# Exchange of the expert-output and transposed-token buffers' homes, and earlier building of the first source one-hots on VectorE

A Trainium2 kernel in raw Bass, reviewed for correctness before it was run.

## The reference

~~~python
import numpy as np
import jax
import jax.numpy as jnp
def _softmax(x, axis=-1):
    return jax.nn.softmax(x, axis=axis)
def _gelu(x):
    return jax.nn.gelu(x, approximate=True)
def _silu(x):
    return jax.nn.silu(x)
def _sigmoid(x):
    return jax.nn.sigmoid(x)
def _layernorm(x, axis=-1, eps=1e-05):
    m = jnp.mean(x, axis=axis, keepdims=True)
    v = jnp.var(x, axis=axis, keepdims=True)
    return (x - m) / jnp.sqrt(v + eps)
def _scatter_add(tgt, idx, src, axis=0):
    return tgt.at[idx].add(src)
def _segment_sum(src, seg, n):
    return jax.ops.segment_sum(src, seg, n)
kernel_name = 'mk_gnn_ffn_d1_gnn_r8_598445'
def setup_inputs(seed: int=0):
    np.random.seed(seed)
    _w = jnp.asarray
    def _rec_inputs():
        import jax
        import jax.numpy as jnp
        _gk = jax.random.key(seed)
        x = -0.0002117 + 1 * jax.random.normal(jax.random.fold_in(_gk, 1), (6250, 256), jnp.float32)
        _s = jax.random.randint(jax.random.fold_in(_gk, 2), (50000,), 0, 6250, jnp.int32)
        _d = jax.random.randint(jax.random.fold_in(_gk, 3), (50000,), 0, 6250, jnp.int32)
        _loop = jnp.arange(6250, dtype=jnp.int32)
        src = jnp.concatenate([_s, _d, _loop])
        dst = jnp.concatenate([_d, _s, _loop])
        _o = jnp.argsort(dst, stable=True)
        src = src[_o]
        dst = dst[_o]
        return (x, src, dst)
    x, src, dst = _rec_inputs()
    def _L0_gnn_setup():
        import jax, jax.numpy as jnp
        import numpy as np
        N_NODES = 12500
        CHANNELS = 256
        REDUCTION = 4
        K = 2
        N_EDGES = 400000
        def _gcn_conv(x, edge_index, W, b):
            N = x.shape[0]
            loop = jnp.arange(N, dtype=edge_index.dtype)
            src = jnp.concatenate([edge_index[0], loop])
            dst = jnp.concatenate([edge_index[1], loop])
            deg = jax.ops.segment_sum(jnp.ones_like(dst, dtype=x.dtype), dst, num_segments=N)
            dis = jnp.where(deg > 0, jax.lax.rsqrt(deg), 0.0)
            norm = dis[src] * dis[dst]
            h = x @ W
            agg = jax.ops.segment_sum(h[src] * norm[:, None], dst, num_segments=N)
            return agg + b
        key = jax.random.key(seed)
        k1, k2, k3, k4 = jax.random.split(key, 4)
        hid = CHANNELS // REDUCTION
        x = jax.random.normal(k1, (N_NODES, CHANNELS), dtype=jnp.float32)
        edge_index = jax.random.randint(k2, (2, N_EDGES), 0, N_NODES, dtype=jnp.int64)
        W1 = jax.random.normal(k3, (CHANNELS, hid), dtype=jnp.float32) / np.sqrt(CHANNELS)
        b1 = jnp.zeros((hid,), dtype=jnp.float32)
        W2 = jax.random.normal(k4, (hid, 2 * K * CHANNELS), dtype=jnp.float32) / np.sqrt(hid)
        b2 = jnp.zeros((2 * K * CHANNELS,), dtype=jnp.float32)
        return {'x': x, 'edge_index': edge_index, 'W1': W1, 'b1': b1, 'W2': W2, 'b2': b2}
    _L0_gnn_all = _L0_gnn_setup()
    _L0_gnn_in = {k: v for k, v in _L0_gnn_all.items() if k in ('W1', 'b1', 'W2', 'b2')}
    del _L0_gnn_all
    def _L0_ffn_setup():
        import jax, jax.numpy as jnp
        import numpy as np
        B, S, H, F, E, K = (8, 512, 256, 512, 16, 2)
        EPS = 1e-05
        key = jax.random.key(seed)
        ks = jax.random.split(key, 9)
        sc = 0.02
        return {'x': jax.random.normal(ks[0], (B, S, H), dtype=jnp.float32), 'gate_w': jax.random.normal(ks[1], (H, E), dtype=jnp.float32) * sc, 'gate_b': jnp.zeros((E,), dtype=jnp.float32), 'w1': jax.random.normal(ks[2], (E, H, F), dtype=jnp.float32) * sc, 'b1': jnp.zeros((E, F), dtype=jnp.float32), 'w2': jax.random.normal(ks[3], (E, F, H), dtype=jnp.float32) * sc, 'b2': jnp.zeros((E, H), dtype=jnp.float32), 'gamma': jnp.ones((H,), dtype=jnp.float32), 'beta': jnp.zeros((H,), dtype=jnp.float32)}
    _L0_ffn_all = _L0_ffn_setup()
    _L0_ffn_in = {k: v for k, v in _L0_ffn_all.items() if k in ('gate_w', 'gate_b', 'w1', 'b1', 'w2', 'b2', 'gamma', 'beta')}
    del _L0_ffn_all
    return {'x': x, 'src': src, 'dst': dst, 'L0_gnn_W1': _L0_gnn_in['W1'], 'L0_gnn_b1': _L0_gnn_in['b1'], 'L0_gnn_W2': _L0_gnn_in['W2'], 'L0_gnn_b2': _L0_gnn_in['b2'], 'L0_ffn_gate_w': _L0_ffn_in['gate_w'], 'L0_ffn_gate_b': _L0_ffn_in['gate_b'], 'L0_ffn_w1': _L0_ffn_in['w1'], 'L0_ffn_b1': _L0_ffn_in['b1'], 'L0_ffn_w2': _L0_ffn_in['w2'], 'L0_ffn_b2': _L0_ffn_in['b2'], 'L0_ffn_gamma': _L0_ffn_in['gamma'], 'L0_ffn_beta': _L0_ffn_in['beta']}
def reference(x, src, dst, L0_gnn_W1, L0_gnn_b1, L0_gnn_W2, L0_gnn_b2, L0_ffn_gate_w, L0_ffn_gate_b, L0_ffn_w1, L0_ffn_b1, L0_ffn_w2, L0_ffn_b2, L0_ffn_gamma, L0_ffn_beta):
    import jax
    import jax.numpy as jnp
    def _L0_gnn_ref(x, edge_index, W1, b1, W2, b2):
        import jax, jax.numpy as jnp
        import numpy as np
        N_NODES = 12500
        CHANNELS = 256
        REDUCTION = 4
        K = 2
        N_EDGES = 400000
        def _gcn_conv(x, edge_index, W, b):
            N = x.shape[0]
            loop = jnp.arange(N, dtype=edge_index.dtype)
            src = jnp.concatenate([edge_index[0], loop])
            dst = jnp.concatenate([edge_index[1], loop])
            deg = jax.ops.segment_sum(jnp.ones_like(dst, dtype=x.dtype), dst, num_segments=N)
            dis = jnp.where(deg > 0, jax.lax.rsqrt(deg), 0.0)
            norm = dis[src] * dis[dst]
            h = x @ W
            agg = jax.ops.segment_sum(h[src] * norm[:, None], dst, num_segments=N)
            return agg + b
        k = K
        C = x.shape[1]
        theta = _gcn_conv(x, edge_index, W1, b1)
        theta = jax.nn.relu(jnp.mean(theta, axis=0))
        theta = theta @ W2 + b2
        theta = 2.0 * jax.nn.sigmoid(theta) - 1.0
        lambdas = jnp.array([1.0] * k + [0.5] * k, dtype=x.dtype)
        init_v = jnp.array([1.0] + [0.0] * (2 * k - 1), dtype=x.dtype)
        coefs = theta.reshape(C, 2 * k) * lambdas + init_v
        out = x[:, :, None] * coefs[None, :, :k] + coefs[None, :, k:]
        return jnp.max(out, axis=-1)
    def _L0_ffn_ref(x, gate_w, gate_b, w1, b1, w2, b2, gamma, beta):
        import jax, jax.numpy as jnp
        import numpy as np
        B, S, H, F, E, K = (8, 512, 256, 512, 16, 2)
        EPS = 1e-05
        gate_logits = x @ gate_w + gate_b
        topk_vals, topk_idx = jax.lax.top_k(gate_logits, K)
        topk_w = jax.nn.softmax(topk_vals, axis=-1)
        h = jax.nn.relu(jnp.einsum('bsh,ehf->bsef', x, w1) + b1)
        expert_out = jnp.einsum('bsef,efh->bseh', h, w2) + b2
        sel = jnp.take_along_axis(expert_out, topk_idx[:, :, :, None], axis=2)
        moe = jnp.sum(topk_w[..., None] * sel, axis=2)
        y = x + moe
        mu = jnp.mean(y, axis=-1, keepdims=True)
        var = jnp.var(y, axis=-1, keepdims=True)
        return (y - mu) / jnp.sqrt(var + EPS) * gamma + beta
    edge_index = jnp.stack([src, dst])
    x = x + _L0_gnn_ref(_layernorm(x, axis=-1), edge_index, L0_gnn_W1, L0_gnn_b1, L0_gnn_W2, L0_gnn_b2)
    x = x + _L0_ffn_ref(_layernorm(x, axis=-1)[None], L0_ffn_gate_w, L0_ffn_gate_b, L0_ffn_w1, L0_ffn_b1, L0_ffn_w2, L0_ffn_b2, L0_ffn_gamma, L0_ffn_beta)[0]
    return x
_drawn_inputs = setup_inputs
def setup_inputs(seed=0):
    import zlib
    import numpy as np
    out = dict(_drawn_inputs(seed))
    spreads = {'L0_gnn_b1': (0.0, 0.325),
     'L0_gnn_b2': (0.0, 0.1),
     'L0_ffn_gate_b': (0.0, 0.297),
     'L0_ffn_b1': (0.0, 0.8),
     'L0_ffn_b2': (0.0, 0.279),
     'L0_ffn_gamma': (1.0, 0.2),
     'L0_ffn_beta': (0.0, 0.1)}
    factors = {'L0_gnn_W1': 8.0}
    for name, (base, spread) in spreads.items():
        noise = np.random.default_rng([zlib.crc32(name.encode()), seed]).standard_normal(out[name].shape)
        drawn = base * np.exp(spread * noise) if base else spread * noise
        out[name] = jnp.asarray(drawn.astype(out[name].dtype))
    for name, factor in factors.items():
        out[name] = (out[name] * factor).astype(out[name].dtype)
    return out
~~~

## The kernel before

This version passed the check below.

Parts that the change does not touch are left out, as marked.

~~~python
import concourse.bass as bass
from concourse import mybir
from contextlib import ExitStack
P = 128
N, C = 6250, 256
EDGES = 106250
HID = 64
E, F = 16, 512
NT = -(-N // P)
LAST = N - (NT - 1) * P
EPS = 1e-5
EC = EDGES // P
ETAIL = EDGES - EC * P
GC = 32
NCH = 832
NG = NCH // GC
LO_BITS = 7
PAD_SRC = 8191
LOD, KA, KB = 98, 8, 8
HD = KA * KB
KT = LOD + KA + KB
DIV_MUL, DIV_SHIFT = 10700, 20
PAD_DST = LOD * (HD + 4)
LAG = 8
BLK = -(-NCH // P)
GT = 7
NGT = NT // GT
DG, _t = [], 0
for _n in (4, 5, 6, 7, 7, 7, 7, 6):
    DG.append((_t, _n))
    _t += _n
NDG = len(DG)
CH, GCH, T2 = [], [], [0]
for _g, (_t, _n) in enumerate(DG):
    GCH.append([])
    for _j, _m in ((0, _n),) if _n <= 4 else ((0, _n // 2), (_n // 2, _n - _n // 2)):
        GCH[-1].append(len(CH))
        CH.append((_g, _j, _m))
    T2.append(T2[-1] + -(-_n // 2))
FG, _t = [], 0
for _n in (1, 4, 6, 8, 8, 8, 8, 4, 2):
    FG.append((_t, _n))
    _t += _n
FADD = (3, 4, 5)
NFG, FT = len(FG), max(n for _, n in FG)
YBUFS, SBUFS = 4, 3
CAP = 6400
MT = (2 * N + E * (P - 1)) // P
XROWS = E * CAP
WCOLS = 2 * C * F // P
W2COLS = C * F // P
W1BUFS = 4
XW = C + 5
XBUFS, OBUFS, HBUFS = 4, 11, 14
SOON, SOON_G, SOLO = 13, 3, 11
XNBUFS = 3
X_AT = E * WCOLS * 4 - 2 * GT * C * 4
TRASH = 2 * NT * P
assert MT <= P and N + P <= CAP
assert sum(n for _, n in DG[:SOON_G + 1]) * 2 * P - E * (P - 1) >= SOON * P and SOON <= E and SOON_G < NDG - 1
assert all((n * DIV_MUL) >> DIV_SHIFT == n // LOD for n in range(PAD_DST + 1)) and HD * LOD == NT * P >= N
assert NG * GC == NCH and NG % 2 == 0 and NGT * GT == NT and sum(n for _, n in DG) == sum(n for _, n in FG) == NT
def build(nc, x, src, dst, gW1, gb1, gW2, gb2, gate_w, gate_b, w1, b1, w2, b2, gamma, beta, out):
    fp32, bf16, fp16 = mybir.dt.float32, mybir.dt.bfloat16, mybir.dt.float16
    i32, u32 = mybir.dt.int32, mybir.dt.uint32
    ALU = mybir.AluOpType
    ACT = mybir.ActivationFunctionType
    AX = mybir.AxisListType
    ds = bass.ds
    ctx = ExitStack()
    with ctx:
        def sb(name, shape, dt):
            return ctx.enter_context(nc.sbuf_tensor(name, shape, dt))
        def sem(name):
            return ctx.enter_context(nc.semaphore(name))
        key_rows = nc.dram_tensor("key_rows", (3, NCH, P), fp16, kind="Internal").ap()
        dis_lin = nc.dram_tensor("dis_lin", (NT * P,), fp32, kind="Internal").ap()
        xs = nc.dram_tensor("xs", (XROWS + P, XW), fp32, kind="Internal").ap()
        ys = nc.dram_tensor("ys", (TRASH + MT * P, C), fp32, kind="Internal").ap()
        W = sb("W", [P, E * WCOLS], fp32)
        XH = sb("XH", [P, NT, C], fp32)
        RB = 14336
        R = sb("R", [P, RB // 4], fp32)
        def carve(base, start):
            at = [start]
            def take(dims, dt):
# ... lines 87 to 94 left out
                at[0] += n
                if len(dims) == 2:
                    v = v.rearrange("p (a b) -> p a b", a=dims[0])
                elif len(dims) == 3:
                    v = v.rearrange("p (a b c) -> p a b c", a=dims[0], b=dims[1])
                elif len(dims) == 4:
                    v = v.rearrange("p (a b c d) -> p a b c d", a=dims[0], b=dims[1], c=dims[2])
                return v
            return take, at
        EARLY = 4
        EARLY_W2 = EARLY * WCOLS // W2COLS
        take, at = carve(W, EARLY * WCOLS * 4)
        iota2 = take([P, 2], bf16)
        oh_lo = [take([GC // 2, P, 2], bf16) for _ in range(2)]
        oh_hi = [take([GC // 2, HD, 2], bf16) for _ in range(2)]
        oh_t = take([2, GC * P], fp16)
        keys = take([2, GC * P], fp16)
# ... lines 112 to 128 left out
        masked = take([3, 8 * P], fp16)
        assert at[0] <= X_AT
        take, at = carve(W, ints)
        dst_i = take([NCH], i32)
# ... lines 133 to 135 left out
        rowsT = take([3, BLK, P], fp16)
        assert at[0] <= X_AT
        take, at = carve(R, 0)
        dlo = take([NCH], bf16)
        dhi = take([NCH], bf16)
        slo = take([NCH], bf16)
        shi = take([NCH], bf16)
        da = take([NCH], bf16)
        db = take([NCH], bf16)
# ... lines 145 to 149 left out
        nmean = take([NT], fp32)
        assert at[0] <= RB
        D_AT = E * W2COLS * 4 + W1BUFS * 2 * F * 4
        take, at = carve(W, D_AT)
        xn = take([XNBUFS, GT, XW], fp32)
        xnT = take([GT, 2, P], fp32)
        bra0 = take([2, 4, P], fp32)
        O_last = take([C], fp32)
        assert at[0] <= X_AT
        take, at = carve(W, X_AT)
        x_in = take([2, GT, C], fp32)
# ... lines 161 to 163 left out
        beta_bc = take([C], fp32)
        assert at[0] <= E * WCOLS * 4
        take, at = carve(W, X_AT)
        gW2_rows = take([4 * C], fp32)
        take, at = carve(R, 0)
        zrows = take([XW], fp32)
        bra1 = take([2, 4, P], fp32)
        brb = [take([2, 4, P], fp32) for _ in range(2)]
        bra = [bra0, bra1]
        assert at[0] <= RB
        take, at = carve(R, XW * 4)
        X3 = take([XBUFS, XW], fp32)
        XT3 = take([2, 2, P], fp32)
        HT3 = take([2, 4, P], fp32)
        ratio = take([XBUFS], fp32)
        denom = take([XBUFS], fp32)
        share = take([XBUFS], fp32)
        first = take([XBUFS], fp32)
        weight = take([XBUFS], fp32)
        home = take([HBUFS], i32)
        O_more = [take([C], fp32) for _ in range(2)]
        assert at[0] <= RB
        take, at = carve(W, D_AT + 4 * XNBUFS * GT * XW)
        O3 = [take([C], fp32) for _ in range(OBUFS - 4)] + [O_last] + O_more
        assert at[0] <= D_AT + 4 * (XNBUFS * GT * XW + GT * 2 * P)
        XB_U = (NDG - 3) % XNBUFS
        take, at = carve(W, D_AT + 4 * XB_U * GT * XW)
        XB3 = take([XBUFS, 4, C // 4], fp32)
        assert at[0] <= D_AT + 4 * (XB_U + 1) * GT * XW
        take, at = carve(W, E * W2COLS * 4)
        b2_bc = take([E, C], fp32)
        assert at[0] <= D_AT
        take, at = carve(W, 0)
        y_two = [take([FT, 2, C], fp32) for _ in range(YBUFS)]
        y_hat = [take([FT, C], fp32) for _ in range(2)]
        scaled = [take([FT, C], fp32) for _ in range(SBUFS)]
        st4 = take([FT, 6], fp32)
        mv4 = take([2, FT, 2], fp32)
        ve4 = take([2, FT], fp32)
        sd4 = take([2, FT], fp32)
        rs4 = take([2, FT], fp32)
        nm4 = take([2, FT], fp32)
        assert at[0] <= X_AT
        ident = sb("ident", [P, P], fp32)
        identb = sb("identb", [P, P], bf16)
        upper = sb("upper", [P, P], bf16)
# ... lines 210 to 218 left out
        gW2_sb = gW2_all[0:HID, :]
        take, at = carve(gW2_all, 0)
        Z1 = take([2, C], fp32)
        Z3 = take([2, C], fp32)
        assert at[0] <= 4 * C * 4
        take, at = carve(gW2_all, 0)
        fin_k = take([SOON, E], fp32)
        posk = take([SOON], fp32)
        assert at[0] <= 4 * C * 4
        gb2_col = sb("gb2_col", [P, 2, 4], fp32)
        zcol = sb("zcol", [P, 2, 4], fp32)
        coef = sb("coef", [P, 2, 4], fp32)
        warm = sb("warm", [P, 2], fp32)
        b1T = sb("b1T", [P, E, 4], fp32)
        b1_rows = sb("b1_rows", [E * 4, P], fp32)
        nmr = sb("nmr", [P, NT], fp32)
        rstd = sb("rstd", [P, NT], fp32)
        vrows = sb("vrows", [P, C], fp32)
        O3.append(vrows[:, :])
        assert len(O3) == OBUFS
        ones1 = sb("ones1", [P, 1], fp32)
        sd = sb("sd", [P, NT], fp32)
        dis = sb("dis", [P, NT], fp32)
        tmpa = sb("tmpa", [P, NT], fp32)
        table = sb("table", [P, 2 * HD], fp16)
        sel = sb("sel", [P, 2], fp16)
        keyp = sb("keyp", [P, 1], fp32)
        wts = sb("wts", [P, NT], fp32)
        vcol = sb("vcol", [P, 2], fp32)
        th = sb("th", [HID, 1], fp32)
        mv2 = sb("mv2", [P, GT, 2], fp32)
        st2 = sb("st2", [P, GT, 6], fp32)
        logit = sb("logit", [P, GT, E], fp32)
        top = sb("top", [P, GT, 8], fp32)
        topi = sb("topi", [P, GT, 8], u32)
        SLOT = sb("SLOT", [P, NT, 2], fp32)
        oh = sb("oh", [P, 2, GT, E], fp32)
        cnt_in = sb("cnt_in", [P, GT + 1, E], bf16)
# ... lines 257 to 278 left out
        PS = ctx.enter_context(nc.psum_tensor("PS", [P, 8, 512], fp32))
# ... lines 280 to 323 left out
        dst_split = sem("dst_split")
        src_split = sem("src_split")
        rows_turned = sem("rows_turned")
        rows_copied = sem("rows_copied")
        rows_stored = sem("rows_stored")
        key_in = [sem("key_in0"), sem("key_in1")]
        deg_onehots = sem("deg_onehots")
        deg_free = sem("deg_free")
        src_hot = sem("src_hot")
        deg_copied = sem("deg_copied")
        deg_turned = sem("deg_turned")
# ... lines 335 to 347 left out
        g_copied = sem("g_copied")
        weighted_ready = sem("weighted_ready")
        scattered = sem("scattered")
        acc_done = sem("acc_done")
# ... lines 352 to 370 left out
        B_DEG, B_ACC, B_G, B_ROWS, B_DIS, B_R = 0, 0, 1, 2, 3, 4
        N_CONSTS = 17
        N_TABLES = 3
        NSLOT = 4 * NG
# ... lines 375 to 384 left out
        xn_ready = sem("xn_ready")
        xn_sent = [sem(f"xn_sent{b}") for b in range(XNBUFS)]
        turned2 = sem("turned2")
        turned2_read = sem("turned2_read")
# ... lines 389 to 402 left out
        def x_loads(g):
            return 16 * (g // 2 + 1) + (16 if g == NDG - 1 else 0)
        def sends(g):
            return 16 * 2 * sum(DG[h][1] for h in range(g % XNBUFS, g + 1, XNBUFS))
        TA = [PS[:, 2 * u:2 * u + 2, :].rearrange("p b c -> p (b c)").rearrange("p (j k m) -> p j k m", k=2, m=P) for u in range(2)]
        AT = [PS[:, 5, 2 * P:3 * P]] * (NDG - 1) + [PS[:, 7, 2 * P:3 * P]]
        TB = PS[:, 4:6, :].rearrange("p b c -> p (b c)").rearrange("p (t c) -> p t c", c=C)
        x3_in = [sem(f"x3_in{b}") for b in range(XBUFS)]
        ROWS_IN = 16 * 5
# ... lines 412 to 456 left out
        with nc.Block() as block:
            @block.gpsimd
            def _(pool):
# ... lines 460 to 493 left out
                const(pool.affine_select(out=rowmask[:, :], in_=rowmask[:, :], compare_op=ALU.is_gt, fill=0.0,
                                         base=LAST, pattern=[[0, 1]], channel_multiplier=-1))
                assert made[0] == N_CONSTS
                link = linker(pool, pool_step)
                pool.iota(colA, pattern=[[1, KA], [0, KB]], base=0, channel_multiplier=0,
# ... lines 499 to 530 left out
                def scatter(g, j):
                    rows = LAST if DG[g][0] + j == NT - 1 else P
                    for k in range(2):
                        nc.gpsimd.indirect_dma_start(
                            out=xs[:, :], out_offset=bass.IndirectOffsetOnAxis(ap=slot_i[0:rows, g % XNBUFS, j, k:k + 1], axis=0),
                            in_=xn[0:rows, g % XNBUFS, j, :], in_offset=None).then_inc(xn_sent[g % XNBUFS], 16)
                def send(t):
                    h, o = t % HBUFS, t % OBUFS
                    pool.wait_ge(o_ready, t + 1)
                    nc.gpsimd.indirect_dma_start(
                        out=ys[:, :], out_offset=bass.IndirectOffsetOnAxis(ap=home[:, h:h + 1], axis=0),
                        in_=O3[o], in_offset=None).then_inc(o_sent[o], 16)
                for g in range(NDG - 1):
                    pool.wait_ge(slots_ready, g + 1)
# ... lines 545 to 554 left out
                for t in range(MT):
                    if 12 <= t < 12 + NT:
                        add_beta(t - 12)
                    send(t)
                pool.wait_ge(base_stored, 16 * len(FADD))
                for g in FADD:
                    t, n = FG[g]
# ... lines 562 to 565 left out
            def _(sp):
# ... lines 567 to 602 left out
                sp.wait_ge(gW2_turned, 1)
                for g in range(2, NG):
                    sp.wait_ge(oht_ready, g - 1)
                    load_keys(g)
                    if g >= NG - 4 and g < NG - 2:
                        load_x(g - (NG - 4))
                sp.wait_ge(acc_done, 1)
                for e in range(EARLY_W2, E):
# ... lines 611 to 614 left out
                        sp.dma_start(b2_bc, b2.rearrange("e c -> (e c)").partition_broadcast(P)).then_inc(b2_in, 16)
                        sp.wait_ge(zrows_set, 3)
                        for e in range(E):
                            sp.dma_start(xs[e * CAP:e * CAP + P, :], zrows).then_inc(pads_in, 16)
                        sp.dma_start(xs[XROWS:XROWS + P, :], zrows).then_inc(pads_in, 16)
                sp.wait_ge(soon_out, 3)
                sp.wait_ge(returned, len(CH))
                sp.wait_ge(x_added, len(CH))
                rows_at = {}
                def row_of(t):
                    if t not in rows_at:
                        n = min(1 if t < SOON or t % 4 else 4, MT - t)
                        for i, row in enumerate(numbers(mybir.EngineType.SP, tile_r, t, n, XROWS)):
                            rows_at[t + i] = row
                    return rows_at.pop(t)
                def load(t):
                    row = row_of(t)
                    for a in range(4):
                        sp.dma_start(XB3[32 * a:32 * a + 32, t % XBUFS],
                                     xs[ds(row, P), a * (C // 4):(a + 1) * (C // 4)].rearrange("(b i) c -> i b c", b=4)
                                     ).then_inc(x3_in[t % XBUFS], 16)
                    sp.dma_start(X3[:, t % XBUFS, :], xs[ds(row, P), :]).then_inc(x3_in[t % XBUFS], 16)
                for g in range(SOON_G - XNBUFS + 1, SOON_G + 1):
                    sp.wait_ge(xn_sent[g % XNBUFS], sends(g))
                sp.wait_ge(xn_sent[XB_U], sends(NDG - 3))
                for t in range(XBUFS):
                    load(t)
                    load_w1(sp, t, expert_of(mybir.EngineType.SP, t))
                for t in range(MT):
                    if t < SOON:
                        sp.wait_ge(mm1_done, t + 1)
                        if t + W1BUFS == SOON:
                            sp.wait_ge(tables_out, 4)
                        load_w1(sp, t + W1BUFS,
                                expert_of(mybir.EngineType.SP, t + W1BUFS))
                    if t + XBUFS < MT:
                        sp.wait_ge(x_turned, t + 1)
                        sp.wait_ge(kept_ready, t + 1)
                        sp.wait_ge(home_ready, t + 1)
                        if t + XBUFS == SOON:
                            for b in range(XNBUFS):
                                sp.wait_ge(xn_sent[b], sends(max(g for g in range(NDG) if g % XNBUFS == b)))
                            sp.wait_ge(pads_in, 16 * (E + 1))
                        load(t + XBUFS)
                    if t >= 68 and t % 4 == 0 and (t - 68) // 4 < len(FADD):
                        t0, n = FG[FADD[(t - 68) // 4]]
                        sp.wait_ge(beta_added, NT)
                        sp.dma_start(out[t0 * P:(t0 + n) * P, :].rearrange("(t p) c -> p t c", p=P),
                                     XH[:, t0:t0 + n, :]).then_inc(base_stored, 16)
                sp.wait_ge(mm2_done, MT)
                for b in range(OBUFS):
                    sp.wait_ge(o_sent[b], 16 * ((MT - 1 - b) // OBUFS + 1))
                def load_y(g):
                    t, n = FG[g]
# ... lines 669 to 688 left out
                for g in range(NFG):
                    if g + YBUFS < NFG:
                        load_y(g + YBUFS)
                    if g not in FADD:
                        store(g)
                for g in range(NFG - len(FADD) - SBUFS, NFG):
                    wait_out(sp, g)
            @block.scalar
            def _(act):
# ... lines 698 to 720 left out
                def junk_row():
                    if len(passed) >= 4:
                        act.wait_ge(ln_step, passed[-4])
                    passed.append(steps[0] + 1)
                    return junk[:, len(passed) % 4, :]
                def sums(k):
                    act.wait_ge(x_in_sem[k], 16 if k < NGT - 1 else 32)
# ... lines 728 to 750 left out
                act.wait_ge(src_ints, 2)
                act.activation(slo, tmp_i, ACT.Copy).then_inc(src_split, 1)
                act.activation(shi, hi_i, ACT.Copy).then_inc(src_split, 1)
                act.wait_ge(gb2_in, 32)
                act.activation(gW2_sb[:, :].rearrange("h (k j p) -> h k j p", k=2, j=4),
# ... lines 756 to 762 left out
                EARLY_X = 28
# ... lines 764 to 771 left out
                def cast(g):
                    u = g % 2
                    act.wait_ge(masked_free, 4 * g + 4)
                    if g >= 2:
                        act.wait_ge(weighted_ready, g - 1)
                    act.activation(g16[:, u], PS[:, B_G + u, 0:2 * GC].rearrange("p (c k) -> p k c", k=2), ACT.Copy
                                   ).then_inc(g_copied, 1)
                normalised = EARLY_X
                for n in range(NSLOT):
# ... lines 781 to 789 left out
                    if n == NSLOT - 8:
                        act.wait_ge(dis_back, 1)
                        act.activation(dis[:, :], PS[:, B_DIS, LOD:LOD + NT], ACT.Copy).then_inc(dis_copied, 1)
                    if n >= 5 and n % 4 == 1:
                        cast(n // 4 - 1)
                    elif normalised < NT and n % 4 == 3:
                        normalise_x(normalised)
                        normalised += 1
                cast(NG - 1)
                assert normalised == NT
                act.activation(warm[:, 0:1], ones1[:, :], ACT.Sigmoid)
                act.wait_ge(v_done, 1)
                act.activation(vrows[:, :], PS[:, 4, 0:C], ACT.Copy).then_inc(v_rows_copied, 1)
                act.wait_ge(v_turned, 1)
                act.activation(vcol[:, :], PS[:, 2, 0:2], ACT.Copy).then_inc(v_copied, 1)
# ... lines 805 to 824 left out
                def normalise(g):
                    t, n = DG[g]
                    act.wait_ge(norm2, g + 1)
                    if g >= XNBUFS:
                        act.wait_ge(xn_sent[g % XNBUFS], sends(g - XNBUFS))
                    act.activation(xn[:, g % XNBUFS, 0:n, C + 4], tokc[:, t:t + n], ACT.Copy)
                    def copy_turned(b):
# ... lines 832 to 863 left out
                def ratio_of(t):
                    b = t % XBUFS
                    act.wait_ge(x3_in[b], ROWS_IN * (t // XBUFS + 1))
                    if t >= XBUFS:
                        act.wait_ge(weight_ready, t - XBUFS + 1)
                    act.activation(ratio[:, b:b + 1], X3[:, b, C:C + 1], ACT.Exp, bias=X3[:, b, C + 1:C + 2], scale=-1.0
                                   ).then_inc(ratio_ready, 1)
# ... lines 871 to 925 left out
            def _(pe):
# ... lines 927 to 942 left out
                for g in range(NG):
                    pe.wait_ge(deg_onehots, g + 1)
                    for c in range(GC):
                        last = nc.tensor.matmul(PS[0:HD, B_DEG, 0:LOD], oh_hi[g % 2][:, c // 2, :, c % 2],
                                                oh_lo[g % 2][:, c // 2, 0:LOD, c % 2],
                                                start=(g == 0 and c == 0), stop=(g == NG - 1 and c == GC - 1))
                    last.then_inc(deg_free, 1)
                pe.wait_ge(deg_copied, 1)
                nc.tensor.transpose(PS[0:LOD, B_G, 0:HD], degT[0:HD, :], ident[0:HD, 0:HD]).then_inc(deg_turned, 1)
# ... lines 952 to 976 left out
                def scatter(n):
                    g, i = n // 4, n % 4
                    if i == 0:
                        pe.wait_ge(weighted_ready, g + 1)
                    for c in range(8 * i, 8 * i + 8):
                        last = nc.tensor.matmul(PS[0:2 * NT, B_ACC, 0:P],
# ... lines 983 to 999 left out
                for n in range(NSLOT - LAG, NSLOT):
                    last = scatter(n)
                pe.wait_ge(scattered, NG)
                pe.sem_inc(acc_done, 1)
                nc.tensor.transpose(PS[:, 7, 0:E * 4], b1_rows[:, :], ident[0:E * 4, 0:E * 4]).then_inc(b1_turned, 1)
# ... lines 1005 to 1054 left out
                def turn2(g, b):
# ... lines 1056 to 1059 left out
                    if T2[g] + b >= 1:
                        pe.wait_ge(turned2_read, T2[g] + b)
                    if b == 0 and g == NDG - 1:
                        spin(6, 8)
                    pe.wait_ge(xn_ready, t + 2 * b + m)
# ... lines 1065 to 1069 left out
                def gate(g, b):
# ... lines 1071 to 1073 left out
                    pe.wait_ge(turned2_read, T2[g] + b + 1)
                    if b == 0 and g >= 1:
                        pe.wait_ge(logits_read, g)
                    for j in range(2 * b, min(2 * b + 2, n)):
# ... lines 1078 to 1141 left out
                pe.wait_ge(soon_out, 3)
                pe.wait_ge(affined, len(CH))
                pe.wait_ge(x_added, len(CH))
                def up(t):
                    u, b = t % 2, t % W1BUFS
                    pe.wait_ge(x_turned, t + 1)
                    pe.wait_ge(w1_in[b], 16 * (t // W1BUFS + 1))
                    if t == 1:
# ... lines 1150 to 1195 left out
            def _(dve):
# ... lines 1197 to 1208 left out
                dve.wait_ge(dst_split, 2)
                def onehot(into, part, g, size):
                    pairs_of = part[:, g * GC:(g + 1) * GC].rearrange("p (c r) -> p c r", r=2).unsqueeze(2)
                    return nc.vector.tensor_tensor(into, pairs_of.to_broadcast([P, GC // 2, size, 2]),
                                                   iota2[:, 0:size, :].unsqueeze(1).to_broadcast([P, GC // 2, size, 2]),
                                                   ALU.is_equal)
                for g in range(NG):
                    if g >= 2:
                        dve.wait_ge(deg_free, g - 1)
                    onehot(oh_lo[g % 2][:, :, 0:LOD, :], dlo, g, LOD)
                    onehot(oh_hi[g % 2], dhi, g, HD).then_inc(deg_onehots, 1)
                    if g == 3:
                        dve.wait_ge(src_in, 32)
                        dve.wait_ge(dst_split, 4)
                        nc.vector.tensor_scalar(tmp_i, src_i, P - 1, None, ALU.bitwise_and).then_inc(src_ints, 1)
                        nc.vector.tensor_scalar(hi_i, src_i, LO_BITS, None, ALU.logical_shift_right).then_inc(src_ints, 1)
                    if g == 20:
                        dve.wait_ge(sq_done, 1)
                        nc.vector.tensor_scalar(lnsq[:, :], lnsq[:, :], 1.0 / C, EPS, ALU.mult, ALU.add).then_inc(var_ready, 1)
                    if g == 21:
                        dve.wait_ge(sd_ready, 1)
                        link(nc.vector.reciprocal(rstd[:, :], sd[:, :]))
                        nc.vector.tensor_tensor(nmr[:, :], nmean[:, :], rstd[:, :], ALU.mult).then_inc(norm_ready, 1)
                dve.wait_ge(deg_free, NG)
                nc.vector.tensor_scalar(degT[0:HD, :], PS[0:HD, B_DEG, 0:LOD], 1.0, None, ALU.add).then_inc(deg_copied, 1)
                dve.wait_ge(tables_set, N_TABLES)
                def select(g):
                    dve.wait_ge(key_in[g % 2], 48 * (g // 2 + 1))
                    if g >= 2:
                        dve.wait_ge(rows_out, 4 * (g - 1))
                    nc.vector.tensor_scalar(oh_t[0:KT, g % 2, :], keys[0:KT, g % 2, :], keyp[0:KT, :], None,
                                            ALU.is_equal).then_inc(oht_ready, 1)
                select(0)
                dve.wait_ge(deg_turned, 1)
                nc.vector.tensor_copy(degA[0:LOD, :], PS[0:LOD, B_G, 0:HD]).then_inc(deg_ready, 1)
                dve.wait_ge(src_split, 2)
                onehot(oh_hi[0][:, :, 0:NT, :], shi, 0, NT).then_inc(src_hot, 1)
                dve.wait_ge(deg_rooted, 1)
                link(nc.vector.reciprocal(disA[0:LOD, :], rootA[0:LOD, :]))
                link(nc.vector.tensor_tensor(rootA[0:LOD, :], disA[0:LOD, :], disA[0:LOD, :], ALU.mult))
                link(nc.vector.tensor_tensor(rootA[0:LOD, :], rootA[0:LOD, :], degA[0:LOD, :], ALU.mult))
                link(nc.vector.tensor_scalar(rootA[0:LOD, :], rootA[0:LOD, :], -0.5, 1.5, ALU.mult, ALU.add))
                link(nc.vector.tensor_tensor(disA[0:LOD, :], disA[0:LOD, :], rootA[0:LOD, :], ALU.mult))
                dve.sem_inc(dis_ready, 1)
                link(nc.vector.tensor_scalar(table[0:LOD, 0:HD], disA[0:LOD, :], 1.0 - 2.0 ** -10, None, ALU.mult))
                link(nc.vector.tensor_tensor(rootA[0:LOD, :], disA[0:LOD, :], table[0:LOD, 0:HD], ALU.subtract))
                nc.vector.tensor_scalar(table[0:LOD, HD:2 * HD], rootA[0:LOD, :], 2048.0, None, ALU.mult
                                        ).then_inc(table_ready, 1)
                for g in range(NG):
                    u = g % 2
                    if g + 1 < NG:
                        select(g + 1)
                    if g >= 1:
                        if g >= 2:
                            dve.wait_ge(weighted_ready, g - 1)
                        onehot(oh_hi[u][:, :, 0:NT, :], shi, g, NT).then_inc(src_hot, 1)
                    if g >= 2:
                        dve.wait_ge(scattered, g - 1)
                    onehot(oh_lo[u], slo, g, P)
                    dve.wait_ge(g_copied, g + 1)
                    dve.wait_ge(src_hot, g + 1)
                    for k in range(2):
                        ins = nc.vector.tensor_tensor(weighted[u][:, :, k * NT:(k + 1) * NT, :], oh_hi[u][:, :, 0:NT, :],
                                                      g16[:, u, k, :].rearrange("p (c r) -> p c r", r=2).unsqueeze(2)
                                                      .to_broadcast([P, GC // 2, NT, 2]), ALU.mult)
                    ins.then_inc(weighted_ready, 1)
                dve.wait_ge(scattered, NG)
                nc.vector.tensor_copy(acc_sb[0:2 * NT, :], PS[0:2 * NT, B_ACC, 0:P]).then_inc(acc_copied, 1)
                dve.wait_ge(dis_copied, 2)
                dve.wait_ge(acc_turned, 1)
                link(nc.vector.tensor_tensor(tmpa[:, :], PS[:, 1, 0:NT], dis[:, :], ALU.add))
                nc.vector.tensor_tensor(wts[:, :], tmpa[:, :], dis[:, :], ALU.mult).then_inc(node_w, 1)
                dve.wait_ge(b1_turned, 1)
                nc.vector.tensor_copy(b1T[:, :, :], PS[:, 7, 0:E * 4].rearrange("p (e j) -> p e j", j=4)
                                      )
                dve.wait_ge(gb2_in, 32)
                dve.wait_ge(z_done, 1)
# ... lines 1286 to 1321 left out
                def route(g):
# ... lines 1323 to 1331 left out
                    if g >= XNBUFS:
                        dve.wait_ge(xn_sent[u], sends(g - XNBUFS))
                    nc.vector.tensor_scalar(xn[:, u, 0:n, C:C + 2], top[:, 0:n, 0:2], 1.0, None, ALU.mult)
                    for j in range(n):
# ... lines 1336 to 1451 left out
                    link(nc.vector.tensor_scalar(et[:, 1:2], et[:, 1:2], float(XROWS), None, ALU.add))
                    link(nc.vector.tensor_scalar(et[:, 0:1], et[:, 0:1], float(E - 1), None, ALU.min))
                    nc.vector.tensor_scalar(et_diag[:, :], identb[:, :], et[:, 0:1], None, ALU.mult).then_inc(tab_ready, 1)
                    nc.vector.tensor_scalar(again_diag[:, :], identb[:, :], et[:, 5:6], None, ALU.mult).then_inc(tab_ready, 1)
                def tables_e():
                    m = MT - SOON
                    dve.wait_ge(tab_turned, 1)
                    nc.vector.tensor_copy(tile_e[:, SOON:MT], PS[0:1, 7, 0:m]).then_inc(tables_out, 1)
                    nc.vector.tensor_copy(tile_r[:, SOON:MT], PS[0:1, 7, P:P + m]).then_inc(tables_out, 1)
                    nc.vector.tensor_copy(et_bc[:, SOON:MT], PS[:, 7, 2 * P:2 * P + m]).then_inc(tables_out, 1)
                    nc.vector.tensor_scalar(again[:, SOON:MT], PS[:, 7, 3 * P:3 * P + m], iota_p[:, :], -1.0e6, ALU.is_gt, ALU.mult
                                            ).then_inc(tables_out, 1)
                def turn_x(t):
                    u, b = t % 2, t % XBUFS
                    dve.wait_ge(x3_in[b], ROWS_IN * (t // XBUFS + 1))
                    if t >= 2:
                        dve.wait_ge(mm1_done, t - 1)
                    nc.vector.transpose(XT3[:, u].rearrange("p k (b i) -> p k b i", b=4),
                                        XB3[:, b].rearrange("p b (j k) -> p k b j", k=2)).then_inc(x_turned, 1)
                def relu(t, e):
                    u = t % 2
                    dve.wait_ge(mm1_done, t + 1)
                    if t >= 2:
                        dve.wait_ge(mm2_done, t - 1)
                    j = 3
                    nc.vector.tensor_scalar(HT3[:, u, j, :], up_out(u, j),
                                            b1T[:, ds(e, 1), j], 0.0, ALU.add, ALU.max).then_inc(relu_dve, 1)
                def home_of(t):
                    b, h = t % XBUFS, t % HBUFS
                    dve.wait_ge(x3_in[b], ROWS_IN * (t // XBUFS + 1))
                    if t >= XBUFS:
                        dve.wait_ge(kept_ready, t - XBUFS + 1)
                    if t >= HBUFS:
                        dve.wait_ge(o_sent[(t - HBUFS) % OBUFS], 16 * ((t - HBUFS) // OBUFS + 1))
                    nc.vector.tensor_scalar(first[:, b:b + 1], X3[:, b, C + 2:C + 3], et_bc[:, t:t + 1], again[:, t:t + 1],
                                            ALU.is_equal, ALU.add).then_inc(first_ready, 1)
                    dve.wait_ge(first_ready, t + 1)
                    nc.vector.tensor_scalar(home[:, h:h + 1], X3[:, b, C + 4:C + 5], first[:, b:b + 1], trash[:, t:t + 1],
                                            ALU.subtract, ALU.min).then_inc(home_ready, 1)
                def share_of(t):
                    b = t % XBUFS
                    dve.wait_ge(ratio_ready, t + 1)
                    nc.vector.tensor_scalar(denom[:, b:b + 1], ratio[:, b:b + 1], 1.0, None, ALU.add).then_inc(denom_ready, 1)
                    dve.wait_ge(denom_ready, t + 1)
                    nc.vector.reciprocal(share[:, b:b + 1], denom[:, b:b + 1]).then_inc(share_ready, 1)
                    dve.wait_ge(share_ready, t + 1)
                    nc.vector.tensor_scalar(weight[:, b:b + 1], first[:, b:b + 1], ratio[:, b:b + 1], share[:, b:b + 1],
                                            ALU.max, ALU.mult).then_inc(weight_ready, 1)
                def base_of(t, e):
                    b = t % XBUFS
                    dve.wait_ge(weight_ready, t + 1)
                    dve.wait_ge(kept_ready, t + 1)
                    if t >= 2:
                        dve.wait_ge(o_ready, t - 1)
                    nc.vector.scalar_tensor_tensor(Z3[:, t % 2, :], b2_bc[:, ds(e, 1), :].rearrange("p o c -> p (o c)"),
                                                   weight[:, b:b + 1], Z1[:, t % 2, :], ALU.mult, ALU.add).then_inc(base_ready, 1)
                def weigh_out(t):
                    u, b, o = t % 2, t % XBUFS, t % OBUFS
                    dve.wait_ge(mm2_done, t + 1)
                    dve.wait_ge(base_ready, t + 1)
                    if t >= OBUFS:
                        dve.wait_ge(o_sent[o], 16 * (t // OBUFS))
                    nc.vector.scalar_tensor_tensor(O3[o], PS[:, 6 * u, 0:C], weight[:, b:b + 1], Z3[:, t % 2, :],
                                                   ALU.mult, ALU.add).then_inc(o_ready, 1)
                home_of(0)
                home_of(1)
                turn_x(0)
                last_route()
                dve.wait_ge(b2_in, 16)
                share_of(0)
                for t in range(MT):
                    if t == SOON:
                        dve.wait_ge(tables_out, 4)
                    e = expert_of(mybir.EngineType.DVE, t)
                    if t + 1 < MT:
                        turn_x(t + 1)
                    if t >= SOLO:
                        relu(t, e)
                    if t + 1 < MT:
                        if t >= 1:
                            home_of(t + 1)
# ... lines 1533 to 1562 left out
                def times_gamma(g, lo, hi):
                    t, n = FG[g]
                    dve.wait_ge(hat_ready, t + hi)
                    if lo == 0 and g >= SBUFS:
                        wait_out(dve, g - SBUFS)
                    ins = nc.vector.tensor_tensor(scaled[g % SBUFS][:, lo:hi], y_hat[g % 2][:, lo:hi],
# ... lines 1569 to 1591 left out
_INS = ['x', 'src', 'dst', 'L0_gnn_W1', 'L0_gnn_b1', 'L0_gnn_W2', 'L0_gnn_b2', 'L0_ffn_gate_w', 'L0_ffn_gate_b',
        'L0_ffn_w1', 'L0_ffn_b1', 'L0_ffn_w2', 'L0_ffn_b2', 'L0_ffn_gamma', 'L0_ffn_beta']
def kernel(**inputs):
# ... lines 1595 to 1600 left out
    for name in _INS:
        a = _np.ascontiguousarray(inputs[name])
        arrays[f"in_{name}"] = a
        args.append(nc.dram_tensor(f"in_{name}", a.shape, _mybir.dt.from_np(a.dtype), kind="ExternalInput").ap())
    args.append(nc.dram_tensor("out_0", (N, C), _mybir.dt.float32, kind="ExternalOutput").ap())
# ... lines 1606 to 1609 left out
~~~

## The change

The change lets the first expert tiles load sooner. The four token staging buffers `XB3` move out of a routed-token buffer that is still being scattered and into space already free by then (`O_last`, `O_more`, `vrows`). Four of the eleven output buffers `O3` take the old place, and VectorE waits for the scatter only when it first needs one of them. In the graph stage, the one-hots for source groups 0 and 1 are built earlier, to fill time in which VectorE waits on the degree matmuls and the first gather.

~~~diff
--- before.py
+++ after.py
@@ -183,13 +183,13 @@
         home = take([HBUFS], i32)
         O_more = [take([C], fp32) for _ in range(2)]
         assert at[0] <= RB
         take, at = carve(W, D_AT + 4 * XNBUFS * GT * XW)
-        O3 = [take([C], fp32) for _ in range(OBUFS - 4)] + [O_last] + O_more
+        O3 = [take([C], fp32) for _ in range(OBUFS - XBUFS)]
         assert at[0] <= D_AT + 4 * (XNBUFS * GT * XW + GT * 2 * P)
         XB_U = (NDG - 3) % XNBUFS
         take, at = carve(W, D_AT + 4 * XB_U * GT * XW)
-        XB3 = take([XBUFS, 4, C // 4], fp32)
+        O3 += [take([C], fp32) for _ in range(XBUFS)]
         assert at[0] <= D_AT + 4 * (XB_U + 1) * GT * XW
         take, at = carve(W, E * W2COLS * 4)
         b2_bc = take([E, C], fp32)
         assert at[0] <= D_AT
@@ -233,10 +233,10 @@
         b1_rows = sb("b1_rows", [E * 4, P], fp32)
         nmr = sb("nmr", [P, NT], fp32)
         rstd = sb("rstd", [P, NT], fp32)
         vrows = sb("vrows", [P, C], fp32)
-        O3.append(vrows[:, :])
-        assert len(O3) == OBUFS
+        XB3 = [b.rearrange("p (b c) -> p b c", b=4) for b in [O_last] + O_more + [vrows[:, :]]]
+        assert len(O3) == OBUFS and len(XB3) == XBUFS
         ones1 = sb("ones1", [P, 1], fp32)
         sd = sb("sd", [P, NT], fp32)
         dis = sb("dis", [P, NT], fp32)
         tmpa = sb("tmpa", [P, NT], fp32)
@@ -629,15 +629,14 @@
                     return rows_at.pop(t)
                 def load(t):
                     row = row_of(t)
                     for a in range(4):
-                        sp.dma_start(XB3[32 * a:32 * a + 32, t % XBUFS],
+                        sp.dma_start(XB3[t % XBUFS][32 * a:32 * a + 32],
                                      xs[ds(row, P), a * (C // 4):(a + 1) * (C // 4)].rearrange("(b i) c -> i b c", b=4)
                                      ).then_inc(x3_in[t % XBUFS], 16)
                     sp.dma_start(X3[:, t % XBUFS, :], xs[ds(row, P), :]).then_inc(x3_in[t % XBUFS], 16)
                 for g in range(SOON_G - XNBUFS + 1, SOON_G + 1):
                     sp.wait_ge(xn_sent[g % XNBUFS], sends(g))
-                sp.wait_ge(xn_sent[XB_U], sends(NDG - 3))
                 for t in range(XBUFS):
                     load(t)
                     load_w1(sp, t, expert_of(mybir.EngineType.SP, t))
                 for t in range(MT):
@@ -1228,8 +1227,11 @@
                     if g == 21:
                         dve.wait_ge(sd_ready, 1)
                         link(nc.vector.reciprocal(rstd[:, :], sd[:, :]))
                         nc.vector.tensor_tensor(nmr[:, :], nmean[:, :], rstd[:, :], ALU.mult).then_inc(norm_ready, 1)
+                dve.wait_ge(src_split, 2)
+                dve.wait_ge(deg_free, NG - 1)
+                onehot(oh_hi[0][:, :, 0:NT, :], shi, 0, NT).then_inc(src_hot, 1)
                 dve.wait_ge(deg_free, NG)
                 nc.vector.tensor_scalar(degT[0:HD, :], PS[0:HD, B_DEG, 0:LOD], 1.0, None, ALU.add).then_inc(deg_copied, 1)
                 dve.wait_ge(tables_set, N_TABLES)
                 def select(g):
@@ -1240,10 +1242,8 @@
                                             ALU.is_equal).then_inc(oht_ready, 1)
                 select(0)
                 dve.wait_ge(deg_turned, 1)
                 nc.vector.tensor_copy(degA[0:LOD, :], PS[0:LOD, B_G, 0:HD]).then_inc(deg_ready, 1)
-                dve.wait_ge(src_split, 2)
-                onehot(oh_hi[0][:, :, 0:NT, :], shi, 0, NT).then_inc(src_hot, 1)
                 dve.wait_ge(deg_rooted, 1)
                 link(nc.vector.reciprocal(disA[0:LOD, :], rootA[0:LOD, :]))
                 link(nc.vector.tensor_tensor(rootA[0:LOD, :], disA[0:LOD, :], disA[0:LOD, :], ALU.mult))
                 link(nc.vector.tensor_tensor(rootA[0:LOD, :], rootA[0:LOD, :], degA[0:LOD, :], ALU.mult))
@@ -1257,15 +1257,17 @@
                 for g in range(NG):
                     u = g % 2
                     if g + 1 < NG:
                         select(g + 1)
-                    if g >= 1:
-                        if g >= 2:
-                            dve.wait_ge(weighted_ready, g - 1)
+                    if g >= 2:
+                        dve.wait_ge(weighted_ready, g - 1)
                         onehot(oh_hi[u][:, :, 0:NT, :], shi, g, NT).then_inc(src_hot, 1)
-                    if g >= 2:
                         dve.wait_ge(scattered, g - 1)
-                    onehot(oh_lo[u], slo, g, P)
+                        onehot(oh_lo[u], slo, g, P)
+                    if g == 0:
+                        onehot(oh_lo[0], slo, 0, P)
+                        onehot(oh_hi[1][:, :, 0:NT, :], shi, 1, NT).then_inc(src_hot, 1)
+                        onehot(oh_lo[1], slo, 1, P)
                     dve.wait_ge(g_copied, g + 1)
                     dve.wait_ge(src_hot, g + 1)
                     for k in range(2):
                         ins = nc.vector.tensor_tensor(weighted[u][:, :, k * NT:(k + 1) * NT, :], oh_hi[u][:, :, 0:NT, :],
@@ -1466,9 +1468,9 @@
                     dve.wait_ge(x3_in[b], ROWS_IN * (t // XBUFS + 1))
                     if t >= 2:
                         dve.wait_ge(mm1_done, t - 1)
                     nc.vector.transpose(XT3[:, u].rearrange("p k (b i) -> p k b i", b=4),
-                                        XB3[:, b].rearrange("p b (j k) -> p k b j", k=2)).then_inc(x_turned, 1)
+                                        XB3[b].rearrange("p b (j k) -> p k b j", k=2)).then_inc(x_turned, 1)
                 def relu(t, e):
                     u = t % 2
                     dve.wait_ge(mm1_done, t + 1)
                     if t >= 2:
@@ -1510,8 +1512,10 @@
                     dve.wait_ge(mm2_done, t + 1)
                     dve.wait_ge(base_ready, t + 1)
                     if t >= OBUFS:
                         dve.wait_ge(o_sent[o], 16 * (t // OBUFS))
+                    if t == OBUFS - XBUFS:
+                        dve.wait_ge(xn_sent[XB_U], sends(NDG - 3))
                     nc.vector.scalar_tensor_tensor(O3[o], PS[:, 6 * u, 0:C], weight[:, b:b + 1], Z3[:, t % 2, :],
                                                    ALU.mult, ALU.add).then_inc(o_ready, 1)
                 home_of(0)
                 home_of(1)
~~~

## The check

The check is the build for the chip, then a run in the instruction-level simulator with its race detector on. The run must end, and the outputs must be finite and agree with the reference within bounds. The ways it can end:

A. it passes
B. a data race: two accesses to the same memory (SBUF, PSUM or DRAM) that nothing orders, a PSUM bank conflict among them
C. a semaphore race: a wait that different increments can meet, or an increment or clear that is not ordered with a wait and can change what the wait sees
D. deadlock or hang: instructions wait on each other for ever, whether the build finds the cycle, the simulator stops, or the run times out
E. NaN or inf turns up in an output or on the way
F. wrong values: finite, but they differ from the reference by more than the check allows
G. a read of memory that was never written or still holds another tile's data, or an access out of bounds
H. the build refuses the kernel: no space, an operand or instruction that the hardware rules do not allow, or a check of the builder such as low-precision accumulation
I. the chip stops the program with an error

## The review, before the run

**New `O3[7..10]`.**
- They lie in `xn[XB_U]`, with `XB_U = (8-3)%3 = 2`. That is bytes 96536 to 100632 of `W`, inside a slot that ends at 103844.
- Groups 2 and 5 use this slot, and group 5 is the last. `sends(5) = 32*(6+7) = 416` is the final count of `xn_sent[2]`.
- The first write is `weigh_out(7)`, and `OBUFS - XBUFS` is 7, so `dve.wait_ge(xn_sent[XB_U], sends(NDG - 3))` comes exactly before it. Writes 8 to 10 follow in VectorE order.
- The transposes and routing of group 5 precede `slots_ready`, and so precede its scatter.
- Pool issues scatter 5 before its `send` loop, so the new wait closes no cycle.
- `scaled[1]` and `scaled[2]` later cover these bytes. The y loads they depend on come after SP's `o_sent` waits for every buffer.

**New `XB3`.**
- `O_last` is at about 115108 to 116132 of `W`, past `bra0` and below `X_AT`. The early graph-stage buffers in `W` end below it, at 113312.
- `O_more` is at about 11500 to 13548 of `R` and overlaps `brb[1]` (9236 to 13332). SP waits `returned` and `x_added` to `len(CH)` = 15 before any load, so every chunk is finished. The same waits already guarded `X3` over `bra1` and part of `brb[0]`.
- `vrows` is read for the transpose behind `v_turned`, which feeds the coefficients and hence `x_added`.
- Reuse is still guarded by `sp.wait_ge(x_turned, t + 1)`. The view is again [128, 4, 64] with unchanged inner strides, so both the DMA slice and the 32x32 transpose see the same shapes.

**The SP wait taken away.**
- Loads of `xs` may now overlap scatter 5. They already could overlap scatters 6 and 7.
- The first 13 tiles are full after groups 0 to 3, and SP still waits for `sends(1)`, `sends(2)` and `sends(3)`. Later groups write other rows.
- All scatters are awaited at `t + XBUFS == SOON`.

**One-hots.**
- `NG` is 26. Degree group 24 is the last to read `oh_hi[0]`, and `deg_free >= 25` means group 24 is done, so `dve.wait_ge(deg_free, NG - 1)` is the exact count.
- `oh_lo[0]`, `oh_hi[1]` and `oh_lo[1]` are written after `deg_free >= NG`.
- `src_hot` gets 1 + 1 + 24 = 26 increments, all from VectorE and in order. The wait for `g + 1` still proves the right group, although two increments precede the wait at g = 0.
- At g = 1 nothing is rebuilt, and `oh_hi[1]` and `oh_lo[1]` hold group 1.
- From g = 2 on, `weighted_ready >= g - 1` and `scattered >= g - 1` still guard reuse.
- PE reads `oh_lo[u]` only after `weighted_ready`, which follows both writes.
- Select 0 and select 1 still precede `weighted` 0, so PE's lag of 8 slots is fed.

**Least trusted place.** `dve.wait_ge(src_split, 2)` now stands ahead of `deg_copied` and `deg_ready`. If ScalarE took the degree root (waiting on `deg_ready`) before the `slo`/`shi` copies, the kernel would deadlock.

The ScalarE lines just before those copies are not shown. What is shown has the copies right after the layer-norm sums and before the `gW2_sb` activation. The old VectorE code waited for `src_split` between `deg_ready` and `deg_rooted`, to fill the gap of the root. That makes sense only if the copies come first. `src_ints` is raised at g = 3 and `sd_ready` is needed by g = 21, both inside the loop.

**Numerics.** The same values are computed from the same operands. No new uninitialised read appears, because each `XB3` block is fully loaded by four DMAs.

Chances: A 86, B 5, C 1, D 4, E 0.5, F 1.5, G 0.5, H 1, I 0.5.

Forecast: A

## The result

The version passed the check. It also gave the right result on a Trainium2 chip.

## Which parts matter

Each of these was run through the same check:

- the change without its part at lines 1232 to 1232 (from `dve.wait_ge(deg_free, NG)`) of the kernel before: deadlocked ("DeadlockException: Deadlock detected! / simulate(): machine quiescent with 10 timeline(s) still parked — deadlock: /   core 0 I-1035: parked on SemWait { wait: SyncWait { sync_type: semaphore, id: 143, ant_name: Some("oht_ready"), wait_mode: sem_ge_imm, wait_value: Some(4), wait_reg: None }, receive_overhead_ns: 0 }")
- the change without its part at lines 1244 to 1267 (from `dve.wait_ge(src_split, 2)`) of the kernel before: failed with a data race ("RaceCondition: Single-core race (core 0) / READ(W) without proper synchronization with prior op WRITE(W) which is DVE instruction #81, but this READ is only synchronized with DVE instructions through #80. / Prior Instruction I-18719 : DVE TensorTensor out=[dt.bfloat16@W_set+26880:[[65536, 128], [128, 16], [1, 98]]] in=[dt.bfloat16@R_set+2528:[[7168, 128], [2, 16], [0, 49], [1, 2]], dt.bfloat16@W_set+16384:[[65536, 128], [0, 16], [1, 98]]] op=AluOpType.is_equal  update:S[src_hot]++1")

## Why

The version passed the check and gave the right result on a Trainium2 chip. The two runs with a part left out both bear on `src_hot`, which ties the early one-hots to the main loop.

**The `src_hot` count.** VectorE both raises and waits for this semaphore. In the changed code the early `onehot(oh_hi[0][:, :, 0:NT, :], shi, 0, NT)` gives 1. The `g == 0` branch gives the second, for group 1. Trips 2 to 25 give one each, so the total is 26. `dve.wait_ge(src_hot, g + 1)` therefore always covers group g's own write. The wait matters even within one engine. The VectorE performance-mode page of the Trainium skill reports stale reads when one Vector instruction reads what the previous one wrote with no semaphore between them.

**Without the early part.** Only 25 increments remain. At g = 0 the wait for 1 is met by group 1's increment, so by the code the multiply would read `oh_hi[0]` with degree group 24's one-hot still in it. At g = 1 nothing is built, and the wait for 2 stands ahead of the next increment, which is VectorE's own one at g = 2. VectorE therefore waits for itself. `select` has by then run for groups 0, 1 and 2, so `oht_ready` stands at 3. The fourth, `select(3)`, comes after VectorE's stopped wait. That matches the printed waiter, `oht_ready` with value 4. The message does not say which engine that waiter is on.

**Without the part at lines 1244 to 1267.** Group 0's one-hot is built twice, so `src_hot` is already 2 before the loop. In trip 1 the wait for 2 therefore no longer depends on group 1's write. The printed write fits this. `shi` starts at element 3 × 832 = 2496 of `R`, and 2528 is 32 further, which is group 1. In `W`, counting the carve without padding, 26880 is `oh_hi[1]`. One surplus increment was enough for a race.

**Reuse of the one-hot buffers.**
- `NG` is 26, so degree group 24 is the last to use `oh_hi[0]`. `dve.wait_ge(deg_free, NG - 1)` waits for 25, which is group 24 finished. A wait for 24 would leave that group's matmuls unordered against the new write (not run).
- `oh_lo[0]`, `oh_hi[1]` and `oh_lo[1]` get their first source one-hots only after `deg_free` reaches `NG`.
- From trip 2 on, `weighted_ready` and `scattered` guard the rewrites as before.

**`O3[7..10]` in a routed-token slot.**
- Slot 2 is used by groups 2 and 5, so `sends(NDG - 3)` is 32 × 13 = 416, the final count.
- `weigh_out(7)` is the first write there, and `if t == OBUFS - XBUFS:` is true exactly at 7. A test one trip later would leave tile 7's write without this wait (not run).

**`XB3` in its new places.** The first loads come after `sp.wait_ge(returned, len(CH))` and `sp.wait_ge(x_added, len(CH))`. Reuse of a buffer waits for `x_turned`.

**Not settled.**
- No run leaves out the new `xn_sent` wait or the buffer exchange, so whether another order would have covered those accesses is open.
- The pass shows that `src_split` is raised in time. The code printed does not show where ScalarE takes the degree root.

## On a chip

Little is left open here, since the version also gave the right result on a Trainium2 chip. For other timings the safety rests on the waits in the code. The VectorE page of the skill is a reason to keep the `src_hot` wait there, because it measured stale reads on trn2 between two consecutive VectorE ops with no semaphore. It also says that one intervening op removed them, and here an `oh_lo` one-hot stands between the write and the multiply, so whether a chip would read stale data without the wait is not shown.

## The review in hindsight

The review was right. The step that decided it was the count "`src_hot` gets 1 + 1 + 24 = 26 increments, all from VectorE and in order", together with the remark that the wait for `g + 1` "still proves the right group". Both runs with a part left out break exactly this: 25 increments deadlock, and a surplus one makes the wait too weak and gives a race.

The exact bound for `deg_free` and the placing of the `xn_sent` wait at tile 7 were also worked with numbers, and the pass agrees with them.

The review gave its least trust to `src_split`. There it argued from what the old wait was good for, because the deciding ScalarE lines are left out. The old order would have run with the copies on either side of the degree root, so that argument was weaker than the counts. The pass bears out its conclusion.

## What to carry to other kernels

When a write that raises a semaphore is moved earlier or out of a loop, recount the increments that stand before each wait, trip by trip. One missing increment stopped this kernel, and one surplus increment left a read unordered with the write it depends on. Do this also where one engine both raises and waits, because on VectorE program order alone does not make a read after a write safe. The added copy and the removed copy of such a write must change together.
